# A change to a kernel

A Trainium2 kernel in raw Bass. Each change is traced through the code before it is run; then its result is given, and at the end why.

## The inputs

From the reference program:

~~~python
kernel_name = 'mk_prb_d2_jaxref_r8_26be14'
~~~

The reference program's inputs, by name, type and shape:

~~~text
L0_attn_x: float32 [32, 256, 128]
L0_attn_Wq: float32 [128, 128]
L0_attn_bq: float32 [128]
L0_attn_Wk: float32 [128, 128]
L0_attn_bk: float32 [128]
L0_attn_Wv: float32 [128, 128]
L0_attn_bv: float32 [128]
L0_attn_Wo: float32 [128, 128]
L0_attn_bo: float32 [128]
L0_ffn_gate_w: float32 [8, 128]
L0_ffn_wg: float32 [8, 128, 176]
L0_ffn_wu: float32 [8, 128, 176]
L0_ffn_wd: float32 [8, 176, 128]
L0_ffn_swg: float32 [128, 352]
L0_ffn_swu: float32 [128, 352]
L0_ffn_swd: float32 [352, 128]
L1_attn_Wq: float32 [128, 128]
L1_attn_bq: float32 [128]
L1_attn_Wk: float32 [128, 128]
L1_attn_bk: float32 [128]
L1_attn_Wv: float32 [128, 128]
L1_attn_bv: float32 [128]
L1_attn_Wu: float32 [128, 128]
L1_attn_bu: float32 [128]
L1_attn_Wo: float32 [128, 128]
L1_attn_bo: float32 [128]
L1_attn_scale: float32 [128]
L1_ffn_w_router: float32 [8, 128]
L1_ffn_w1: float32 [8, 128, 512]
L1_ffn_b1: float32 [8, 512]
L1_ffn_w2: float32 [8, 512, 128]
L1_ffn_b2: float32 [8, 128]
~~~

## The kernel

This version passes the check below. Parts that the changes do not touch are left out, as marked.

~~~python
import itertools
from contextlib import ExitStack
import concourse.bass as bass
import numpy as np
from concourse import mybir
from concourse.alu_op_type import AluOpType as ALU
F32 = mybir.dt.float32
I32 = mybir.dt.int32
BF16 = mybir.dt.bfloat16
F32R = mybir.dt.float32r
ACT = mybir.ActivationFunctionType
AX = mybir.AxisListType.X
P = 128
B, S, C = 32, 256, 128
TOK = B * S
NT = TOK // P
GT = 4
NG = NT // GT
ST = 16
NS = NT // ST
GPS = ST // GT
E = 8
K = 2
SLOTS = 256
HALF = SLOTS // P
SUB = 2 * HALF
NHALVES = (K * TOK - E) // SLOTS + E
NTILES = (NHALVES + 1) // 2
REGION = TOK + SLOTS
DUMMY = E * REGION
NDUMMY = 2 * NTILES - K * TOK // SLOTS
ROW = C + 4
TOK2, FIRST, GATE = C, C + 1, C + 2
TRASH = K * TOK
# ... lines 35 to 38 left out
ROWTILES = P // 32
# ... lines 40 to 47 left out
NARROW = 32
F1 = 512
NC1 = F1 // P
W0COLS = 2 * F0P + 2 * C
W1COLS = F1 + NC1 * C + NC1 + C
LN_EPS = 1e-5
RMS_EPS = 1e-8
# ... lines 55 to 61 stand in the diff
          {1: (0, 1, 2, 3), 3: (4, 5), 4: (6, 7), **{n - 3: (n,) for n in range(8, 16)}})
# ... lines 63 to 69 left out
     13: (3, ("", "a", "b", "c")), 14: (3, ("d", "e", "f", "")), 15: (3, ("", "g", "h", "i")), 16: (3, ("j", "", "", ""))},
# ... lines 71 to 103 stand in the diff
    return sum(len(g) for s, g in LOGITS[layer].items() if s < step)
# ... lines 105 to 111 left out
    return sum(has_sums(m, n) for m in range(layer + 1) for n in range(STEPS1) if m < layer or n <= step)
# ... lines 113 to 116 left out
    blocks = {
        "ident": np.eye(P),
        "before": p[:, None] < p[None, :],
        "causal": 0.5 * (p[:, None] <= p[None, :]),
        "heads0": p[:, None] // D0 == p[None, :] // D0,
        "heads1": 0.5 * (p[:, None] // D1 == p[None, :] // D1),
# ... lines 123 to 134 left out
    return np.concatenate([b.astype(np.float32) for b in blocks.values()], axis=1), at
# ... lines 136 to 140 left out
        self.e, self.sem, self.n = engine, sem, 0
# ... lines 142 to 145 left out
def build(nc, t, out):
    const_np, at = constants()
    with ExitStack() as ctx:
        pe, dve, act, pool, sp = nc.tensor, nc.vector, nc.scalar, nc.gpsimd, nc.sync
        def sb(name, shape, dt=F32):
# ... lines 151 to 157 stand in the diff
        xT_at = nc.sbuf_base + -nc.sbuf_base % 64
        xT = nc.alloc_sbuf_tensor_at("xT", [P, NT, P], F32, offset=xT_at)
# ... lines 160 to 166 stand in the diff
        ones = sb("ones", [P, P])
# ... lines 168 to 183 left out
        less, tmp, place, tmp2 = (c[:, 0:ST, :] for c in cells)
# ... lines 185 to 191 stand in the diff
        tiles_f = sb("tiles_f", [P, NG + 2, E])
        full_i, full_f = sb("full_i", [P, E], I32), sb("full_f", [P, E])
        before = [sb(f"before{i}", [P, NG + 1, 8 + E]) for i in range(2)]
        tiles_sum = sb("tiles_sum", [P, NG + 1])
# ... lines 196 to 203 stand in the diff
        address = [sb(f"address{i}", [P, 2, HALF], I32) for i in range(NSIDE)]
        sums_t = sb("sums_t", [P, 3 * P])
        v_heads = [sb(f"v_heads{i}", [P, GT, ROWTILES, HEADS32 + 1, D1]) for i in range(2)]
        def const(name):
            a, n = at[name]
# ... lines 209 to 215 stand in the diff
# ... lines 216 to 226 left out
        rows = [[a0(f"rows{i}", [P, ST, ROW]) for i in range(NS)]]
# ... lines 228 to 236 left out
        pads = a0("pads", [P, E, HALF, ROW])
# ... lines 238 to 244 left out
        a1 = plan_of("a1")
# ... lines 246 to 253 stand in the diff
        uo1 = [a1(f"uo{i}", [P, 512]) for i in range(2)]
        u1 = [a1(f"u{1 - i}", [P, 512]) for i in range(2)][::-1]
        kh1 = [[a1(f"kh{i}{s}", [P, 512]) for s in range(HEADS32)] for i in range(2)]
        th1 = [a1(f"th{i}", [P, 512]) for i in range(2)]
# ... lines 258 to 263 stand in the diff
        x_hi = [ex(f"x_hi{i}", [P, 512], F32R) for i in range(2)]
        x_lo = [ex(f"x_lo{i}", [P, 512], F32R) for i in range(2)]
        tile_out = [ex(f"tile_out{i}", [P, SUB, C]) for i in range(NOUT)]
        w_hi = [ex(f"w_hi{i}", [P, 2, 512], F32R) for i in range(2)]
# ... lines 268 to 276 stand in the diff
        w_lo = [[nc.alloc_sbuf_tensor_at(f"ex_w_lo{layer}{i}", [P, 2, (W0COLS, W1COLS)[layer]], F32R, offset=a)
                 for i, a in enumerate(places)] for layer, places in enumerate(stage_at)]
        pair = [ctx.enter_context(nc.psum_tensor(f"pair{i}", [P, 1024], F32)) for i in range(4)]
        bank = [pair[i // 2][:, 512 * (i % 2):512 * (i % 2 + 1)] for i in range(8)]
        x_dma = [sem(f"x_dma{g}") for g in range(NG)]
        const_dma, small_dma, out_dma = sem("const_dma"), sem("small_dma"), sem("out_dma")
# ... lines 283 to 288 stand in the diff
        var_ready, rstd_ready, shift_ready, rows_ready = sem("var_ready"), sem("rstd_ready"), sem("shift_ready"), sem("rows_ready")
        tr_done, xT_ready = sem("tr_done"), sem("xT_ready")
        sums_done, sums_here = sem("sums_done"), sem("sums_here")
        logits_done, logits_here, chosen, shifted = sem("logits_done"), sem("logits_here"), sem("chosen"), sem("shifted")
        exps_here, ranks_done, ranks_read = sem("exps_here"), sem("ranks_done"), sem("ranks_read")
        placed, planned = sem("placed"), sem("planned")
        table_made, table_done = sem("table_made"), sem("table_done")
        send_dma = [sem(f"send_dma{i}") for i in range(NS)]
        q0_done, kv0_done, q0_exp, k0_exp, v0_ready = sem("q0_done"), sem("kv0_done"), sem("q0_exp"), sem("k0_exp"), sem("v0_ready")
        q0_ready, k0_ready, state0_done, kvT0_ready = sem("q0_ready"), sem("k0_ready"), sem("state0_done"), sem("kvT0_ready")
        mix0_done, mix0_ready, y0_done, x_att = sem("mix0_done"), sem("mix0_ready"), sem("y0_done"), sem("x_att")
# ... lines 300 to 309 stand in the diff
        q1_exp, k1_exp, v1_tanh, u1_tanh = sem("q1_exp"), sem("k1_exp"), sem("v1_tanh"), sem("u1_tanh")
        q1_max, k1_max, q1_ready, v1_ready, u1_ready, kh1_ready = sem("q1_max"), sem("k1_max"), sem("q1_ready"), sem("v1_ready"), sem("u1_ready"), sem("kh1_ready")
        kt_done, ktok_ready, state1_done, kv1_ready = sem("kt_done"), sem("ktok_ready"), sem("state1_done"), sem("kv1_ready")
        en_done, en_copied, en_pool, en_dve, av_done = sem("en_done"), sem("en_copied"), sem("en_pool"), sem("en_dve"), sem("av_done")
# ... lines 314 to 319 left out
        by_token = back[0:TRASH, :].rearrange("(s p k) c -> p s (k c)", p=P, k=K)
        def Xg(g):
            return X[:, GT * g:GT * g + GT, :]
        def xTg(g):
# ... lines 324 to 343 stand in the diff
            for g in range(GPS):
                load_x(g)
            sp.wait_ge(weight0_dma, 16)
# ... lines 347 to 370 stand in the diff
                    if n == layer * EARLY_TILES:
# ... lines 372 to 395 stand in the diff
# ... lines 396 to 559 left out
            def rows_to_columns(layer, n, b):
                i = layer * NTILES + n
                if n >= 1:
# ... lines 563 to 569 stand in the diff
                    wh, wl = w_hi[i % 2][:, h, c0:c0 + P], w_lo[i // NTILES][i % NSTAGE][:, h, c0:c0 + P]
# ... lines 571 to 632 left out
            def next_layer_read(n):
                if n in EX_COLUMNS:
# ... lines 635 to 640 stand in the diff
# ... lines 641 to 681 left out
            def energies(e, s):
                i = 2 * e + s
                if i == 0:
# ... lines 685 to 691 stand in the diff
                    tok = slice(tile * P, (tile + 1) * P)
# ... lines 693 to 707 left out
# ... lines 708 to 714 stand in the diff
                        m = pe.matmul(bank[3][32 * j:32 * j + 32, tile * P:(tile + 1) * P],
                                      v_heads[e % 2][:, tile, j, s:s + 2, :].rearrange("p s d -> p (s d)"), en1[j // 2][i % 2][:, c:c + P],
                                      start=False, stop=(s == HEADS32 - 1 and tile == GT - 1), skip_group_check=True)
                m.then_inc(av_done, 1)
# ... lines 719 to 796 left out
        def vector_program():
# ... lines 798 to 815 left out
            def shifts(layer, g):
                a = GT * g
                dve.wait_ge(rstd_ready, layer * NG + g + 1)
                dve.scalar_tensor_tensor(shift[:, a:a + GT], moments[:, a:a + GT, 0], -1.0, rstd[:, a:a + GT], ALU.mult, ALU.mult).then_inc(shift_ready, 1)
# ... lines 820 to 824 left out
                own(dve.tensor_tensor(tmp[:], tmp[:], over_j(const("first")), ALU.mult))
# ... lines 826 to 834 left out
                own(dve.tensor_tensor(tmp[:], tmp[:], over_j(const("first")), ALU.mult))
# ... lines 836 to 854 left out
            def slots(layer, s):
                own(dve.tensor_tensor(tmp[:], place[:], m1[:], ALU.mult))
# ... lines 857 to 864 stand in the diff
# ... lines 865 to 867 left out
                own(dve.tensor_tensor(p2[:], e2[:], p1[:], ALU.mult))
# ... lines 869 to 877 stand in the diff
                begin, mine, end, part = (c[:] for c in cells)
# ... lines 879 to 902 left out
                own(dve.tensor_tensor(part, mine, const("first").unsqueeze(1).to_broadcast([P, NG + 1, E]), ALU.mult))
# ... lines 904 to 911 left out
                dve.tensor_scalar(spread[:, 1, :], ident[:, 0:80], tile_of[:, 1:2], None, ALU.mult).then_inc(table_made, 1)
# ... lines 913 to 921 stand in the diff
                s, names = ROUTE[layer].get(step, NO_ROUTE)
# ... lines 923 to 941 left out
                dve.tensor_copy(before_bf[:], const("before"))
# ... lines 943 to 1029 left out
            def split_weights(layer, n):
# ... lines 1031 to 1034 left out
                dve.tensor_tensor(w_lo[layer][i % NSTAGE][:, 0:k, 0:u], stage[layer][i % NSTAGE][:, 0:k, 0:u], w_hi[i % 2][:, 0:k, 0:u].bitcast(F32), ALU.subtract).then_inc(w_lo_here, 1)
            def split_rows(layer, n, b):
                i = layer * NTILES + n
# ... lines 1038 to 1052 stand in the diff
                dve.tensor_tensor(gate, gate1, gate2, ALU.add)
                dve.scalar_tensor_tensor(address[i % NSIDE][:], other, 0.0, r[:, :, :, TOK2], ALU.not_equal, ALU.add).then_inc(side_ready, 1)
# ... lines 1055 to 1064 left out
            def weigh1(n):
                i = NTILES + n
                o = tile_out[i % NOUT]
# ... lines 1068 to 1084 stand in the diff
                m = dve.memset(hid[i][1][:], 0.0)
# ... lines 1086 to 1088 left out
            for n in range(NTILES + 1):
                if n + 1 < NTILES:
# ... lines 1091 to 1102 stand in the diff
                for name in EX_ROUTE.get(n, ""):
# ... lines 1104 to 1121 left out
            def state1(g):
                dve.wait_ge(state1_done, g + 1)
                dve.tensor_tensor(blocks(kv1[g % 2][:]), blocks(bank[2][:, 0:2 * P]),
                                  const("heads1").unsqueeze(1).to_broadcast([P, 2, P]), ALU.mult).then_inc(kv1_ready, 1)
            def mask_energies(e, s):
                i = 2 * e + s
# ... lines 1128 to 1135 stand in the diff
                    dve.wait_ge(y1_done, e - 1)
# ... lines 1137 to 1142 left out
            def add_attention1(y):
                r = rms[:, y % 2, :, :]
                dve.wait_ge(y1_done, y + 1)
                for i in range(GT):
# ... lines 1147 to 1152 stand in the diff
                if 0 <= x < NG:
# ... lines 1154 to 1167 left out
                if new:
# ... lines 1169 to 1175 stand in the diff
                    statistics(1, n)
# ... lines 1177 to 1184 left out
            for n in range(NTILES + 1):
                if n >= 2:
                    weigh1(n - 2)
                if n + 1 < NTILES:
# ... lines 1189 to 1200 stand in the diff
            for dst, src in ((gates[:], t["gates"]), (cols[:], t["cols"]), (bias_raw[:], t["bias"]), (pad_addresses[:], t["pad_addresses"])):
# ... lines 1202 to 1330 left out
            def gelu(n, c):
# ... lines 1332 to 1336 left out
                for h in range(halves(n)):
# ... lines 1338 to 1357 stand in the diff
                if n < NTILES:
# ... lines 1359 to 1368 stand in the diff
# ... lines 1369 to 1414 left out
            for step in range(LEAD, STEPS1):
                g, e, y = step - LEAD, step - LEAD - 1, step - LEAD - 2
                new, old, last = 0 <= g < NG, 0 <= e < NG, 0 <= y < NG
                if new:
# ... lines 1419 to 1425 stand in the diff
# ... lines 1426 to 1428 left out
                if last:
# ... lines 1430 to 1436 stand in the diff
# ... lines 1437 to 1452 left out
            for n in range(NTILES):
# ... lines 1454 to 1461 left out
# ... lines 1462 to 1468 stand in the diff
            act.wait_ge(out_dma, 16 * NG)
        def pool_program():
# ... lines 1471 to 1473 left out
            def inverse_deviation(layer, g, groups=1):
                a, n = GT * g, GT * groups
                pool.wait_ge(var_ready, layer * NG + g + groups)
                pool.tensor_tensor(rstd[:, a:a + n], variance[:, a:a + n], minus_half[:, 0:n], ALU.pow).then_inc(rstd_ready, groups)
            def send(layer, s, a, b):
                if a == 0:
# ... lines 1480 to 1487 stand in the diff
            pool.wait_ge(small_dma, NSMALL * 16)
            pool.tensor_copy(pads[:, 0:NDUMMY, :, TOK2], pad_addresses[:, E:NPAD, :]).then_inc(pads_made, 1)
# ... lines 1490 to 1496 stand in the diff
                    send(0, sends[0], sends[1], (sends[1] + sends[2]) // 2)
# ... lines 1498 to 1518 stand in the diff
                pool.affine_select(out=blocks(en1[1][i % 2][:]), in_=blocks(en1[1][i % 2][:]), pattern=[[0, 8], [1, P]], compare_op=ALU.is_ge,
                                   fill=0.0, base=0, channel_multiplier=-1).then_inc(en_pool, 1)
# ... lines 1521 to 1523 left out
            for step in range(LEAD, STEPS1):
                e, y = step - LEAD - 1, step - LEAD - 2
                old, last = 0 <= e < NG, 0 <= y < NG
                sends = SENDS[1].get(step)
# ... lines 1528 to 1549 stand in the diff
        scalar_program()
        pool_program()
def kernel(**inputs):
# ... lines 1553 to 1555 left out
    def padded(a, n):
        return np.concatenate([a, np.zeros((*a.shape[:-1], n - a.shape[-1]), a.dtype)], axis=-1)
# ... lines 1558 to 1568 left out
    arrays = {
# ... lines 1570 to 1576 stand in the diff
# ... lines 1577 to 1592 left out
~~~

## The check

Each version is built for the chip and then run in the instruction-level simulator with its race detector on. The run must end, and the outputs must be finite and agree with the reference within bounds. A version can fail by a data race, a semaphore race, a deadlock, NaN or inf, wrong values, a read of memory that it has not written, or a refusal by the build. The simulator fills memory that was never written with NaN and refuses most reads of bytes that still belong to an earlier tile. The race detector takes semaphore waits and drains, with what follows from them, as order. Queue order serves between TensorE's matmuls and transposes, except in the row-tile case below; on another engine it does not order a compute instruction's write after an earlier compute instruction's read, whatever the distance. It also counts as data races, when nothing orders them, two engines on one PSUM bank and 32-partition quadrant, reads included; two matmuls from different row tiles of one tiling mode into one bank and quadrant; and two Pool instructions in which different Q7 cores both read or both write the same 16 partitions, the cores being counted from each operand's start partition. A wait on an engine's compute instruction covers its earlier compute instructions. Most reads of SBUF or PSUM bytes last written under another tensor's name are refused, padding included.

## Change 1, to the kernel above

~~~diff
--- before.py
+++ after.py
@@ -55,7 +55,7 @@
 GATE_EPS = 1e-20
 BIG = 3.0e38
 STATS = ({0: (0, 1, 2, 3), 1: (4, 5), 2: (6, 7), 3: (8, 9), 4: (10,), 5: (11,), 6: (12,), 7: (13, 14), 8: (15,)},
-         {n - 5: (n,) for n in range(8, 16)})
+         {n - 5: (n,) for n in range(11, 16)})
 COLUMNS = ({s + 1: g for s, g in STATS[0].items()},
            {1: (0, 1, 2, 3), 2: (4, 5), 3: (6, 7), **{n - 4: (n,) for n in range(8, 16)}})
 LOGITS = ({s + (2 if s else 1): g for s, g in STATS[0].items()},
@@ -71,33 +71,35 @@
 )
 NO_ROUTE = (0, ("", "", "", ""))
 SENDS = ({3 * i + 5 + j: (i, 11 * j, min(11 * j + 11, 32)) for i in range(4) for j in range(3)},
-         {2: (0, 0, 6), 3: (0, 6, 12), 4: (0, 12, 17), 5: (0, 17, 22), 6: (0, 22, 27), 7: (0, 27, 32),
-          8: (1, 0, 7), 9: (1, 7, 14), 10: (1, 14, 20), 11: (1, 20, 26), 12: (1, 26, 32),
-          13: (2, 0, 7), 14: (2, 7, 14), 15: (2, 14, 20), 16: (2, 20, 26), 17: (2, 26, 32),
-          18: (3, 0, 4), 19: (3, 4, 8), 20: (3, 8, 14)})
-SENDS_LAST = {0: (3, 14, 24), 1: (3, 24, 28), 2: (3, 28, 32)}
-EARLY = 5
+         {2: (0, 0, 8), 3: (0, 8, 16), 4: (0, 16, 20), 5: (0, 20, 24), 8: (0, 24, 26), 9: (0, 26, 28), 10: (0, 28, 32),
+          11: (1, 0, 7), 12: (1, 7, 14), 13: (1, 14, 21), 14: (1, 21, 28), 15: (1, 28, 32),
+          16: (2, 0, 7), 17: (2, 7, 14), 18: (2, 14, 18), 19: (2, 18, 22), 20: (2, 22, 28)})
+SENDS_LAST = {0: ((2, 28, 32), (3, 0, 8)), 1: ((3, 8, 16),), 2: ((3, 16, 22),), 3: ((3, 22, 27),), 4: ((3, 27, 32),)}
+EARLY = 6
 EARLY_TILES = (4 * (EARLY + 1) - 7) // 2
 EARLY_SUPER = EARLY // GPS
 LEAD = 2
 STEPS0 = NG + LEAD + 2
 STEPS1 = NG + LEAD + 3
+DVE_MASKS = NG - 2
 NSTAGE, NIN, NOUT, NJOIN, NSIDE = 4, 4, 4, 3, 6
-EX_JOIN = {2 * g + 12: g for g in range(11)}
-EX_STATS = {2 * g + 14: g for g in range(8)}
-EX_RSTD = {19: 0, 27: 4}
-EX_SHIFT = {24: (0, 1, 2, 3), 34: (4, 5, 6, 7)}
-EX_ROWS = {25: 0, 27: 1, 29: 2, 30: 3}
-EX_COLUMNS = {26: 0, 28: 1, 30: 2, 31: 3}
-EX_LOGITS, EX_EXPS, EX_RANKS = 32, 34, 35
-EX_ROUTE = {33: "ab", 34: "c", 35: "de", 36: "fgh"}
+EX_STATS = {12: 0, 14: 1, 16: 2, 19: 3, 21: 4, 24: 5, 26: 6, 29: 7, 31: 8, 34: 9, 36: 10}
+EX_SHIFT = {22: (0, 1, 2, 3), 33: (4, 5, 6, 7)}
+EX_ROWS = {23: 0, 24: 1, 25: 2, 26: 3}
+EX_COLUMNS = {24: 0, 25: 1, 26: 2, 27: 3}
+EX_LOGITS, EX_EXPS, EX_RANKS = 28, 30, 31
+EX_ROUTE = {29: "ab", 30: "c", 31: "de", 32: "fgh"}
+EX_RSTD = {4: (0, 1, 2, 3), 8: (4, 5, 6, 7), 10: (8, 9, 10)}
+GATHERS = {4: (11, 0, 4), 5: (11, 4, 8), 6: (12, 0, 8), 7: (13, 0, 8), 8: (14, 0, 8), 9: (15, 0, 8)}
 LAST_JOIN = {max(2 * g + 9, 2 * EARLY + 9 + g): g for g in range(14)}
 LAST_ADD = {n + 2: g for n, g in LAST_JOIN.items() if g < 13}
-LAST_STORE = {n + 4: g for n, g in LAST_JOIN.items() if g < 12}
+LAST_STORE = {n + 4: g for n, g in LAST_JOIN.items() if n + 4 < NTILES}
 def last_tile(layer, g):
     return min(2 * max(g, EARLY * layer) + 5, NTILES - 1)
 def halves(n):
     return 1 if n % NTILES == NTILES - 1 and NHALVES % 2 else 2
+def masked_by_dve(e):
+    return e >= DVE_MASKS
 def columns_before(layer, step):
     return sum(len(g) for s, g in COLUMNS[layer].items() if s < step)
 def logits_before(layer, step):
@@ -151,7 +153,8 @@
             return ctx.enter_context(nc.sbuf_tensor(name, shape, dt))
         def sem(name):
             return ctx.enter_context(nc.semaphore(name))
-        sent = nc.dram_tensor("sent", (DUMMY + NDUMMY * SLOTS, ROW), F32, kind="Internal").ap()
+        sent = [nc.dram_tensor(f"sent{n}", (DUMMY + NDUMMY * SLOTS, (C, ROW)[n]), F32, kind="Internal").ap() for n in range(2)]
+        outs = nc.dram_tensor("outs", (DUMMY + NDUMMY * SLOTS, C), F32, kind="Internal").ap()
         padding = nc.dram_tensor("padding", (E * SLOTS, ROW), F32, kind="Internal").ap()
         back = nc.dram_tensor("back", (TRASH + 2 * NPAD * SLOTS, C), F32, kind="Internal").ap()
         X = sb("X", [P, NT, C])
@@ -160,7 +163,7 @@
         place_of_xT = sb("place_of_xT", [P, NT * P + 16])
         consts = sb("consts", [P, const_np.shape[1]])
         w_attn1 = sb("w_attn1", [P, 5 * C])
-        gates = sb("gates", [P, 2, C])
+        gates = sb("gates", [P, 2, NARROW])
         cols = sb("cols", [P, 4])
         bo1 = sb("bo1", [P, C])
         ones_bf = sb("ones_bf", [P, P], BF16)
@@ -185,7 +188,8 @@
         logit = [sb(f"logit{i}", [P, ST, E]) for i in range(2)]
         choice_bf = sb("choice_bf", [P, ST, E], BF16)
         best, second, z, p1, p2, den, e2, sl, sl2 = (sb(f"gatev{i}", [P, ST]) for i in range(9))
-        slot_i = [sb(f"slot{k}", [P, NS, ST], I32) for k in range(K)]
+        slot_i = [[sb(f"slot{n}{k}", [P, NS, ST], I32) for k in range(K)] for n in range(2)]
+        gates_tok = sb("gates_tok", [P, K, NT])
         scan = [sb(f"scan{i}", [P, 8 + ST, E]) for i in range(2)]
         ends = sb("ends", [P, NG + 1, E])
         tiles_i = sb("tiles_i", [P, NG + 1, E], I32)
@@ -196,8 +200,8 @@
         past = sb("past", [P, 1 + (NG + 1) * E])
         tile_of = sb("tile_of", [P, 3])
         spread = sb("spread", [P, 2, 80])
-        tile_first = [sb(f"tile_first{n}", [P, 2 * NTILES]) for n in range(2)]
-        table_i = [sb(f"table_i{n}", [P, 2, 2 * NTILES], I32) for n in range(2)]
+        tile_first = sb("tile_first", [P, 2 * NTILES])
+        table_i = [sb(f"table_i{n}", [P, NTILES, 4], I32) for n in range(2)]
         starts_i = [sb(f"starts_i{n}", [P, E], I32) for n in range(2)]
         rms = sb("rms", [P, 2, 4, GT])
         gate_t = [sb(f"gate_t{i}", [P, 4, 2, HALF]) for i in range(NSIDE)]
@@ -209,7 +213,7 @@
             return consts[:, a:a + n]
         ident = const("ident")
         wo1s = w_attn1[:, 4 * C:5 * C]
-        ARENA = 104 * 1024
+        ARENA = 105 * 1024 + 704
         arena = nc.sbuf_base
         arena += -arena % 64
         fence = sb("arena", [P, (ARENA + 64) // 4])
@@ -246,8 +250,8 @@
         rows1 = [a1("rows1", [P, ST, ROW])]
         a1("gap1", [P, 2 * W1COLS - ST * ROW])
         rows1 = [*rows1, *[a1(f"rows{i}", [P, ST, ROW]) for i in (3, 2)][::-1]]
-        k1 = a1("k", [P, 512])
-        a1("gap", [P, NSTAGE * 2 * W0COLS + NIN * SUB * ROW - 2 * W1COLS - 2 * ST * ROW - 512])
+        tile_in1 = [a1("tile_in1", [P, SUB, ROW])]
+        a1("gap", [P, NSTAGE * 2 * W0COLS + NIN * SUB * ROW - 2 * W1COLS - 2 * ST * ROW - SUB * ROW])
         q1 = [a1(f"q{i}", [P, 512]) for i in range(2)]
         e1 = [a1(f"e{i}", [P, 512]) for i in range(2)]
         sq1 = a1("sq", [P, 512])
@@ -258,6 +262,7 @@
         ktok1 = a1("ktok", [P, 2 * P])
         kv1 = [a1(f"kv{i}", [P, 2 * P]) for i in range(2)]
         en1 = [[a1(f"en{half}{i}", [P, 1024]) for i in range(2)] for half in range(2)]
+        k1 = a1("k", [P, 512])
         ex = plan_of("ex")
         stage0 = [ex(f"stage{i}", [P, 2, W0COLS]) for i in range(NSTAGE)]
         tile_in = [ex(f"tile_in{i}", [P, SUB, ROW]) for i in range(NIN)]
@@ -268,9 +273,10 @@
         hid = [[ex(f"hid{i}{c}", [P, 512]) for c in range(NC1)] for i in range(2)]
         gate_s = [ex(f"gate_s{i}", [P, 512]) for i in range(2)]
         b2o = ex("b2o", [P, 2, C])
-        ex("gap", [P, 1024])
+        ex("gap", [P, 1024 + 512])
         joined = [ex(f"joined{i}", [P, GT, K, C]) for i in range(NJOIN)]
         rows.append([ex("rows0", [P, ST, ROW])] + rows1)
+        tile_in = [tile_in, [ex(f"tile_in1{i}", [P, SUB, ROW]) for i in range(NIN - 1)] + tile_in1]
         stage_at = ([arena + i * 8 * W0COLS for i in range(NSTAGE)], [xT_at + i * 20 * P * 4 for i in range(3)] + [arena])
         stage1 = [nc.alloc_sbuf_tensor_at(f"ex_stage1{i}", [P, 2, W1COLS], F32, offset=a) for i, a in enumerate(stage_at[1])]
         stage = (stage0, stage1)
@@ -283,6 +289,7 @@
         weight0_dma, weight1_dma = sem("weight0_dma"), sem("weight1_dma")
         w0_hi_here, w0_lo_here, xT_hi_here, xT_lo_here = sem("w0_hi_here"), sem("w0_lo_here"), sem("xT_hi_here"), sem("xT_lo_here")
         consts1_made = sem("consts1_made")
+        zeros_made, empty_dma = sem("zeros_made"), sem("empty_dma")
         dummy_dma, padding_dma, tails_dma = sem("dummy_dma"), sem("padding_dma"), sem("tails_dma")
         dve_own, act_own, pool_own = sem("dve_own"), sem("act_own"), sem("pool_own")
         consts_made, pads_made = sem("consts_made"), sem("pads_made")
@@ -300,10 +307,12 @@
         sg_done, su_done, sh_tanh, sh_s_ready, sh_ready = sem("sg_done"), sem("su_done"), sem("sh_tanh"), sem("sh_s_ready"), sem("sh_ready")
         in_dma = [sem(f"in_dma{i}") for i in range(NIN)]
         stage_dma = [sem(f"stage_dma{i}") for i in range(NSTAGE)]
+        put_dma = [sem(f"put_dma{i}") for i in range(NOUT)]
         ret_dma = [sem(f"ret_dma{i}") for i in range(NOUT)]
         w_hi_here, w_lo_here, x_hi_here, x_lo_here = sem("w_hi_here"), sem("w_lo_here"), sem("x_hi_here"), sem("x_lo_here")
         xt_done, up_done, act_done, hid_ready = sem("xt_done"), sem("up_done"), sem("act_done"), sem("hid_ready")
         down_done, side_ready, out_ready = sem("down_done"), sem("side_ready"), sem("out_ready")
+        gathered_dma = [sem(f"gathered_dma{i}") for i in range(NJOIN)]
         joined_dma = [sem(f"joined_dma{i}") for i in range(NJOIN)]
         x_joined = sem("x_joined")
         q1_done, k1_done, v1_done, u1_done = sem("q1_done"), sem("k1_done"), sem("v1_done"), sem("u1_done")
@@ -324,20 +333,24 @@
             return xT[:, GT * g:GT * g + GT, :]
         def flat(ap):
             return ap.rearrange("p a b -> p (a b)")
+        def flat_heads(ap):
+            return ap[:].rearrange("p i n s d -> p (i n s d)").rearrange("p (a b) -> p a b", b=C)
         def blocks(ap, b=P):
             return ap.rearrange("p (a b) -> p a b", b=b)
         def returns(i):
-            return HALF * halves(i)
+            return halves(i) * (1 if i < NTILES else HALF)
+        def results_dma(i):
+            return (put_dma, ret_dma)[i // NTILES][i % NOUT]
         def returned(i):
-            return 16 * sum(returns(j) for j in range(i % NOUT, i + 1, NOUT))
+            return 16 * sum(returns(j) for j in range(i % NOUT, i + 1, NOUT) if j // NTILES == i // NTILES)
         def results_back(engine, i):
             for j in range(i - NOUT + 1, i + 1):
-                engine.wait_ge(ret_dma[j % NOUT], returned(j))
+                engine.wait_ge(results_dma(j), returned(j))
         def load_results(engine, n):
-            layer, g = n // NG, n % NG
+            g = n % NG
             if n >= NJOIN:
                 engine.wait_ge(x_joined, n - NJOIN + 1)
-            engine.dma_start(joined[n % NJOIN][:].rearrange("p s k c -> p s (k c)"), by_token[:, GT * g:GT * (g + 1), :]).then_inc(joined_dma[n % NJOIN], 16)
+            engine.dma_start(joined[n % NJOIN][:].rearrange("p s k c -> p s (k c)"), by_token[:, GT * g:GT * (g + 1), :]).then_inc(joined_dma[g % NJOIN], 16)
         def sync_program():
             def load_x(g):
                 sp.dma_start(Xg(g), x_in[:, GT * g:GT * (g + 1), :]).then_inc(x_dma[g], 16)
@@ -347,24 +360,37 @@
             for g in range(GPS, NG):
                 load_x(g)
             sp.wait_ge(pads_made, 1)
-            sp.dma_start(sent[DUMMY:DUMMY + NDUMMY * SLOTS, :].rearrange("(n p) c -> p n c", p=P),
-                         pads[:, 0:NDUMMY, :, :].rearrange("p n s c -> p (n s) c")).then_inc(dummy_dma, 16)
+            for n in range(2):
+                sp.dma_start(sent[n][DUMMY:DUMMY + NDUMMY * SLOTS, :].rearrange("(n p) c -> p n c", p=P),
+                             pads[:, 0:NDUMMY, :, 0:(C, ROW)[n]].rearrange("p n s c -> p (n s) c")).then_inc(dummy_dma, 16)
             sp.wait_ge(pads_made, 2)
             sp.dma_start(padding.rearrange("(n p) c -> p n c", p=P),
                          pads[:].rearrange("p n s c -> p (n s) c")).then_inc(padding_dma, 16)
+            def load_pair(ap, most):
+                return nc.values_load_multi_w_load_instructions(
+                    ap, engines=[mybir.EngineType.SP], min_val=0, max_val=most,
+                    skip_runtime_bounds_check_because="the table holds rows of tiles and numbers of experts, made on the chip")[1]
+            def put_results(n, *first):
+                for h in range(halves(n)):
+                    sp.dma_start(outs[bass.ds(first[h], SLOTS), :].rearrange("(p s) c -> p s c", p=P),
+                                 tile_out[n % NOUT][:, HALF * h:HALF * (h + 1), :]).then_inc(put_dma[n % NOUT], 16)
+            sp.wait_ge(zeros_made, 1)
+            empty = outs.rearrange("(p n r) c -> p n (r c)", p=P, r=4)
+            for n in range(0, empty.shape[1], 17):
+                sp.dma_start(empty[:, n:n + 17, :], flat(flat_heads(v_heads[1])[:, 0:GT, :]).unsqueeze(1).to_broadcast([P, 17, 4 * C])).then_inc(empty_dma, 16)
+            places = []
             for layer in range(2):
+                width = (C, ROW)[layer]
                 sp.wait_ge(planned, layer + 1)
                 sp.wait_ge(padding_dma, 16)
                 for e in range(E):
                     r = sp.value_load(starts_i[layer][0:1, e:e + 1], min_val=0, max_val=DUMMY - SLOTS)
-                    sp.dma_start(sent[bass.ds(r, SLOTS), :].rearrange("(p s) c -> p s c", p=P),
-                                 padding[e * SLOTS:(e + 1) * SLOTS, :].rearrange("(p s) c -> p s c", p=P)).then_inc(tails_dma, 16)
+                    sp.dma_start(sent[layer][bass.ds(r, SLOTS), :].rearrange("(p s) c -> p s c", p=P),
+                                 padding[e * SLOTS:(e + 1) * SLOTS, 0:width].rearrange("(p s) c -> p s c", p=P)).then_inc(tails_dma, 16)
                 if layer == 1:
-                    for s in range(NS - 1):
+                    for s in range(EARLY_SUPER + 1):
                         sp.wait_ge(send_dma[s], SEND16 * 2)
                     sp.wait_ge(u1_done, NG)
-                    sp.wait_ge(kt_done, NG)
-                    sp.wait_ge(kh1_ready, NG)
                 ncols = (W0COLS, W1COLS)[layer]
                 for n in range(NTILES):
                     i = layer * NTILES + n
@@ -372,24 +398,30 @@
                         for s in range(NS):
                             sp.wait_ge(send_dma[s], SEND16 * (layer + 1))
                         sp.wait_ge(tails_dma, 16 * E * (layer + 1))
-                        sp.wait_ge(dummy_dma, 16)
+                        sp.wait_ge(dummy_dma, 32)
                     if i - NIN >= 0:
                         sp.wait_ge(xt_done, i - NIN + 1)
-                        sp.wait_ge(side_ready, i - NIN + 1)
-                    for h in range(2):
-                        first = sp.value_load(table_i[layer][0:1, 1, 2 * n + h:2 * n + h + 1], min_val=0, max_val=DUMMY + (NDUMMY - 1) * SLOTS)
-                        sp.dma_start(tile_in[i % NIN][:, HALF * h:HALF * (h + 1), :],
-                                     sent[bass.ds(first, SLOTS), :].rearrange("(p s) c -> p s c", p=P)).then_inc(in_dma[i % NIN], 16)
+                        if i - NIN >= NTILES:
+                            sp.wait_ge(side_ready, i - NIN - NTILES + 1)
+                    firsts = load_pair(table_i[layer][0:1, n, 0:2], DUMMY + (NDUMMY - 1) * SLOTS)
+                    for h, first in enumerate(firsts):
+                        sp.dma_start(tile_in[i // NTILES][i % NIN][:, HALF * h:HALF * (h + 1), 0:width],
+                                     sent[layer][bass.ds(first, SLOTS), :].rearrange("(p s) c -> p s c", p=P)).then_inc(in_dma[i % NIN], 16)
                     if i - NSTAGE >= 0:
                         sp.wait_ge(out_ready, i - NSTAGE + 1)
-                    for h in range(2):
-                        e = sp.value_load(table_i[layer][0:1, 0, 2 * n + h:2 * n + h + 1], min_val=0, max_val=E - 1)
+                    if i == NOUT:
+                        sp.wait_ge(empty_dma, 16 * len(range(0, empty.shape[1], 17)))
+                    if layer == 0:
+                        places.append(firsts)
+                        if n >= NOUT:
+                            put_results(n - NOUT, *places[n - NOUT])
+                    for h, e in enumerate(load_pair(table_i[layer][0:1, n, 2:4], E - 1)):
                         sp.dma_start(stage[layer][i % NSTAGE][:, h, 0:ncols],
                                      t[f"experts{layer}"][bass.ds(e, 1), :, :].rearrange("a p n -> p (a n)")).then_inc(stage_dma[i % NSTAGE], 16)
                 if layer == 0:
-                    for g in range(len(EX_JOIN), NG):
-                        results_back(sp, last_tile(0, g))
-                        load_results(sp, g)
+                    for n in range(NTILES - NOUT, NTILES):
+                        sp.wait_ge(out_ready, n + 1)
+                        put_results(n, *places[n])
         def tensor_program():
             def transposes(layer, g, b):
                 i = layer * NG + g
@@ -563,7 +595,7 @@
                     pe.wait_ge(x_lo_here, i)
                 pe.wait_ge(in_dma[i % NIN], 32 * (i // NIN + 1))
                 for s in range(HALF * halves(n)):
-                    m = pe.transpose(bank[b][:, s * P:(s + 1) * P], tile_in[i % NIN][:, s, 0:C], ident)
+                    m = pe.transpose(bank[b][:, s * P:(s + 1) * P], tile_in[i // NTILES][i % NIN][:, s, 0:C], ident)
                 m.then_inc(xt_done, 1)
             def product(o, i, c0):
                 for h in range(halves(i)):
@@ -635,6 +667,8 @@
                     pe.wait_ge(xT_ready, NG + EX_COLUMNS[n] + 1)
                 if n == EX_LOGITS:
                     pe.wait_ge(logits_here, NG + GPS)
+                if n == EX_RANKS:
+                    pe.wait_ge(ranks_read, NS + 1)
             pe.wait_ge(mix0_ready, NG)
             rows_to_columns(0, 0, 6)
             for n in range(NTILES + 1):
@@ -685,7 +719,7 @@
                     pe.wait_ge(ranks_read, NS + 1)
                 if i >= 1:
                     pe.wait_ge(en_dve, i)
-                    pe.wait_ge(en_copied, i)
+                    pe.wait_ge(en_copied, min(i, 2 * DVE_MASKS))
                 pe.wait_ge(q1_ready, e + 1)
                 pe.wait_ge(kh1_ready, e + 1)
                 for tile in range(GT):
@@ -708,7 +742,7 @@
             def gather(e, s):
                 i = 2 * e + s
                 pe.wait_ge(en_dve, i + 1)
-                pe.wait_ge(en_pool, i + 1)
+                pe.wait_ge(en_pool, min(i + 1, 2 * DVE_MASKS))
                 for tile in range(GT):
                     for j in range(ROWTILES):
                         c = ((j % 2) * GT + tile) * P
@@ -857,8 +891,12 @@
                 own(dve.tensor_tensor(tmp2[:], place[:], m2[:], ALU.mult))
                 own(dve.tensor_reduce(sl[:], tmp[:], AX, ALU.add))
                 own(dve.tensor_reduce(sl2[:], tmp2[:], AX, ALU.add))
-                dve.tensor_copy(slot_i[0][:, s, :], sl[:])
-                own(dve.tensor_copy(slot_i[1][:, s, :], sl2[:]))
+                own(dve.tensor_copy(slot_i[layer][0][:, s, :], sl[:]))
+                m = dve.tensor_copy(slot_i[layer][1][:, s, :], sl2[:])
+                if layer == 0:
+                    m.then_inc(placed, 1)
+                else:
+                    own(m)
             def probabilities(layer, s):
                 dve.wait_ge(exps_here, layer * NS + s + 1)
                 own(dve.tensor_reduce(z[:], score[:], AX, ALU.add))
@@ -869,9 +907,14 @@
             def row_gates(layer, s):
                 own(dve.scalar_tensor_tensor(den[:], p1[:], GATE_EPS if layer == 0 else 0.0, p2[:], ALU.add, ALU.add))
                 own(dve.reciprocal(sl2[:], den[:]))
-                dve.tensor_copy(rows[layer][s][:, :, TOK2], const("twice")[:, ST * s:ST * s + ST])
-                own(dve.tensor_tensor(rows[layer][s][:, :, GATE], p1[:], sl2[:], ALU.mult))
-                dve.tensor_tensor(rows[layer][s][:, :, GATE + 1], p2[:], sl2[:], ALU.mult).then_inc(placed, 1)
+                if layer == 0:
+                    for k, p in enumerate((p1, p2)):
+                        m = dve.tensor_tensor(gates_tok[:, k, ST * s:ST * s + ST], p[:], sl2[:], ALU.mult)
+                    own(m)
+                else:
+                    dve.tensor_copy(rows[layer][s][:, :, TOK2], const("twice")[:, ST * s:ST * s + ST])
+                    own(dve.tensor_tensor(rows[layer][s][:, :, GATE], p1[:], sl2[:], ALU.mult))
+                    dve.tensor_tensor(rows[layer][s][:, :, GATE + 1], p2[:], sl2[:], ALU.mult).then_inc(placed, 1)
             def order_of_tiles(layer, s):
                 regions = const("regions").unsqueeze(1)
                 number = const("number")
@@ -913,9 +956,9 @@
             def tile_table(layer, s):
                 b = (0, 3)[layer]
                 dve.wait_ge(table_done, layer + 1)
-                dve.tensor_scalar(table_i[layer][:, 1, :], bank[b][:, 0:2 * NTILES], float(SLOTS), None, ALU.mult)
-                own(dve.tensor_copy(tile_first[layer][:], bank[b][:, 80:80 + 2 * NTILES]))
-                dve.tensor_scalar(table_i[layer][:, 0, :], tile_first[layer][:], -1.0, float(E), ALU.mult, ALU.add).then_inc(planned, 1)
+                dve.tensor_scalar(table_i[layer][:, :, 0:2], blocks(bank[b][:, 0:2 * NTILES], 2), float(SLOTS), None, ALU.mult)
+                own(dve.tensor_copy(tile_first[:], bank[b][:, 80:80 + 2 * NTILES]))
+                dve.tensor_scalar(table_i[layer][:, :, 2:4], blocks(tile_first[:], 2), -1.0, float(E), ALU.mult, ALU.add).then_inc(planned, 1)
             routing = {"a": first_choice, "b": without_first, "c": second_choice, "d": read_ranks, "e": scan_ranks,
                        "f": slots, "g": probabilities, "h": row_gates, "i": order_of_tiles, "j": tile_table}
             def route(layer, step, slot):
@@ -1038,15 +1081,15 @@
                 dve.wait_ge(x_hi_here, i + 1)
                 a = slice(0, SLOTS * halves(n))
                 dve.tensor_tensor(x_lo[i % 2][:, a], bank[b][:, a], x_hi[i % 2][:, a].bitcast(F32), ALU.subtract).then_inc(x_lo_here, 1)
-            def side(layer, n):
-                i = layer * NTILES + n
-                r = tile_in[i % NIN][:].rearrange("p (h s) c -> p h s c", h=2)
+            def side(n):
+                i = NTILES + n
+                r = tile_in[i // NTILES][i % NIN][:].rearrange("p (h s) c -> p h s c", h=2)
                 other, gate1, gate2, gate = (gate_t[i % NSIDE][:, k, :, :] for k in range(4))
-                mine = tile_first[layer][:, 2 * n:2 * n + 2].unsqueeze(2).to_broadcast([P, 2, HALF])
+                mine = tile_first[:, 2 * n:2 * n + 2].unsqueeze(2).to_broadcast([P, 2, HALF])
                 dve.wait_ge(in_dma[i % NIN], 32 * (i // NIN + 1))
-                if i >= NSIDE:
+                if n >= NSIDE:
                     j = i - NSIDE
-                    dve.wait_ge(ret_dma[j % NOUT], returned(j))
+                    dve.wait_ge(results_dma(j), returned(j))
                 own(dve.tensor_tensor(other, r[:, :, :, FIRST], mine, ALU.subtract))
                 dve.scalar_tensor_tensor(gate1, other, 0.0, r[:, :, :, GATE], ALU.is_equal, ALU.mult)
                 own(dve.scalar_tensor_tensor(gate2, other, 0.0, r[:, :, :, GATE + 1], ALU.not_equal, ALU.mult))
@@ -1068,17 +1111,26 @@
                 by_half = o[:].rearrange("p (h s) c -> p h s c", h=2)
                 b2 = stage[1][i % NSTAGE][:, :, F1 + NC1 * C + NC1:F1 + NC1 * C + NC1 + C]
                 gate = gate_t[i % NSIDE][:, 3, :, :].rearrange("p h s -> p (h s)")
-                dve.wait_ge(ret_dma[i % NOUT], returned(i - NOUT))
+                dve.wait_ge(results_dma(i - NOUT), returned(i - NOUT))
                 dve.wait_ge(down_done, i + 1)
                 own(dve.tensor_tensor(b2o[:], b2, bo1[:].unsqueeze(1).to_broadcast([P, 2, C]), ALU.add))
                 k = halves(n)
                 own(dve.tensor_tensor(by_half[:, 0:k], blocks(bank[5 + n % 2], C).rearrange("p (h s) c -> p h s c", h=2)[:, 0:k],
                                       b2o[:, 0:k].unsqueeze(2).to_broadcast([P, k, HALF, C]), ALU.add))
                 dve.tensor_tensor(o[:, 0:HALF * k], o[:, 0:HALF * k], gate[:, 0:HALF * k].unsqueeze(2).to_broadcast([P, HALF * k, C]), ALU.mult).then_inc(out_ready, 1)
-            def collect(layer, g):
-                n = layer * NG + g
+            def collect0(g):
+                dve.wait_ge(gathered_dma[g % NJOIN], 16 * GT * K * (g // NJOIN + 1))
+                for k in range(K):
+                    for j in range(GT):
+                        x, n = X[:, GT * g + j, :], GT * g + j
+                        m = dve.scalar_tensor_tensor(x, joined[g % NJOIN][:, j, k, :], gates_tok[:, k, n:n + 1], x, ALU.mult, ALU.add)
+                    if k == 0:
+                        own(m)
+                m.then_inc(x_joined, 1)
+            def collect1(g):
+                n = NG + g
                 j = joined[n % NJOIN]
-                dve.wait_ge(joined_dma[n % NJOIN], 16 * (n // NJOIN + 1))
+                dve.wait_ge(joined_dma[g % NJOIN], 16 * (g // NJOIN + 1))
                 own(dve.tensor_tensor(Xg(g), Xg(g), j[:, :, 0, :], ALU.add))
                 dve.tensor_tensor(Xg(g), Xg(g), j[:, :, 1, :], ALU.add).then_inc(x_joined, 1)
             for i in range(2):
@@ -1091,12 +1143,10 @@
                     split_weights(0, n + 1)
                     split_rows(0, n + 1, 6)
                 if n < NTILES:
-                    side(0, n)
-                if n < NTILES:
                     hidden0(n, 0)
                     hidden0(n, 1)
                 if n in EX_STATS:
-                    collect(0, EX_STATS[n])
+                    collect0(EX_STATS[n])
                     statistics(1, EX_STATS[n])
                 for g in EX_SHIFT.get(n, ()):
                     shifts(1, g)
@@ -1128,8 +1178,10 @@
                 dve.wait_ge(en_done, i + 1)
                 if i >= 2:
                     dve.wait_ge(av_done, i - 1)
-                dve.tensor_tensor(blocks(en1[0][i % 2][:]), blocks(pair[2][:]),
-                                  const("causal").unsqueeze(1).to_broadcast([P, 8, P]), ALU.mult).then_inc(en_dve, 1)
+                for half in range(2 if masked_by_dve(e) else 1):
+                    m = dve.tensor_tensor(blocks(en1[half][i % 2][:]), blocks(pair[2 + half][:]),
+                                          const("causal").unsqueeze(1).to_broadcast([P, 8, P]), ALU.mult)
+                m.then_inc(en_dve, 1)
             def gated(e):
                 dve.wait_ge(av_done, 2 * (e + 1))
                 if e >= 2:
@@ -1147,6 +1199,8 @@
                     m = dve.scalar_tensor_tensor(X[:, GT * y + i, :], bank[2][:, i * C:(i + 1) * C], r[:, 3, i:i + 1],
                                                  X[:, GT * y + i, :], ALU.mult, ALU.add)
                 m.then_inc(x_new, 1)
+            for g in EX_RSTD[10]:
+                shifts(1, g)
             for step in range(LEAD, STEPS1):
                 g, e, y, x = (step - LEAD - i for i in range(4))
                 new, old, last = 0 <= g < NG, 0 <= e < NG, 0 <= y < NG
@@ -1169,7 +1223,7 @@
                     units1(g)
                 route(1, step, 1)
                 for n in STATS[1].get(step, ()):
-                    collect(0, n)
+                    collect0(n)
                 if new:
                     state1(g)
                 for n in STATS[1].get(step, ()):
@@ -1189,12 +1243,12 @@
                     split_weights(1, n + 1)
                     split_rows(1, n + 1, 4)
                 if n < NTILES:
-                    side(1, n)
+                    side(n)
                 if n in LAST_ADD:
-                    collect(1, LAST_ADD[n])
+                    collect1(LAST_ADD[n])
             weigh1(NTILES - 1)
             for g in range(len(LAST_ADD), NG):
-                collect(1, g)
+                collect1(g)
         def scalar_program():
             own = Chain(act, act_own)
             act.dma_start(consts[:], t["consts"]).then_inc(const_dma, 16)
@@ -1338,20 +1392,17 @@
                     of_half = slice(SLOTS * h, SLOTS * (h + 1))
                     m = act.activation(hid[n % 2][c][:, of_half], bank[c][:, of_half], ACT.Gelu, bias=stage[1][i % NSTAGE][:, h, b1:b1 + 1])
                 m.then_inc(act_done, 1)
-            def weigh0(i):
+            def results0(i):
                 if i >= NOUT:
-                    act.wait_ge(ret_dma[i % NOUT], returned(i - NOUT))
-                act.wait_ge(side_ready, i + 1)
+                    act.wait_ge(results_dma(i - NOUT), returned(i - NOUT))
                 act.wait_ge(down_done, i + 1)
-                for s in range(HALF * halves(i)):
-                    m = act.activation(tile_out[i % NOUT][:, s, :], bank[7][:, s * C:(s + 1) * C], ACT.Copy,
-                                       scale=gate_t[i % NSIDE][:, 3, s // HALF, s % HALF:s % HALF + 1])
-                m.then_inc(out_ready, 1)
+                a = slice(0, SLOTS * halves(i))
+                act.activation(flat(tile_out[i % NOUT][:])[:, a], bank[7][:, a], ACT.Copy).then_inc(out_ready, 1)
             split_weights(0, 0)
             split_rows(0, 0, 6)
             for n in range(NTILES + 1):
                 if n >= 2:
-                    weigh0(n - 2)
+                    results0(n - 2)
                 if n + 1 < NTILES:
                     split_weights(0, n + 1)
                     split_rows(0, n + 1, 6)
@@ -1359,10 +1410,7 @@
                     silu(n, 0)
                     silu(n, 1)
                 else:
-                    weigh0(n - 1)
-                if n in EX_JOIN:
-                    results_back(act, last_tile(0, EX_JOIN[n]))
-                    load_results(act, EX_JOIN[n])
+                    results0(n - 1)
                 if n in EX_COLUMNS:
                     columns(1, EX_COLUMNS[n], 6)
                 if n in EX_ROWS:
@@ -1419,7 +1467,7 @@
                     minus_exp(q1_done, g, 0, e1[0], q1_max, q1_exp)
                 if last:
                     squares(y)
-                if old:
+                if old and not masked_by_dve(e):
                     copy_energies(e, 0)
                 if has_sums(1, step):
                     keep_sums(1, step, 0 if last else P, P * (1 + len(LOGITS[1].get(step, ()))))
@@ -1430,7 +1478,7 @@
                     totals(y)
                 if step in LOGITS[1]:
                     keep_logits(1, step)
-                if old:
+                if old and not masked_by_dve(e):
                     copy_energies(e, 1)
                 if new:
                     queries1(g)
@@ -1462,7 +1510,7 @@
                 if n in LAST_STORE:
                     store(LAST_STORE[n])
             for g in range(len(LAST_STORE), NG):
-                if g + 2 < NG:
+                if len(LAST_JOIN) <= g + 2 < NG:
                     results_back(act, NTILES + last_tile(1, g + 2))
                     load_results(act, NG + g + 2)
                 store(g)
@@ -1480,8 +1528,8 @@
                     pool.wait_ge(placed, layer * NS + s + 1)
                 for jk in range(a, b):
                     j, k = jk // K, jk % K
-                    pool.indirect_dma_start(out=sent, out_offset=bass.IndirectOffsetOnAxis(ap=slot_i[k][:, s, j:j + 1], axis=0),
-                                            in_=rows[layer][s][:, j, :], in_offset=None).then_inc(send_dma[s], 16)
+                    pool.indirect_dma_start(out=sent[layer], out_offset=bass.IndirectOffsetOnAxis(ap=slot_i[layer][k][:, s, j:j + 1], axis=0),
+                                            in_=rows[layer][s][:, j, 0:(C, ROW)[layer]], in_offset=None).then_inc(send_dma[s], 16)
             for n in STATS[0][0]:
                 inverse_deviation(0, n)
             own(pool.memset(pads[:], 0.0))
@@ -1490,7 +1538,8 @@
             for n in STATS[0][1]:
                 inverse_deviation(0, n)
             for i in range(2):
-                pool.memset(v_heads[i][:], 0.0)
+                m = pool.memset(v_heads[i][:], 0.0)
+            m.then_inc(zeros_made, 1)
             for step in range(LEAD, STEPS0):
                 sends = SENDS[0].get(step)
                 if sends:
@@ -1498,21 +1547,31 @@
                 for n in STATS[0].get(step, ()):
                     inverse_deviation(0, n)
                 if step == LEAD:
-                    pool.wait_ge(dummy_dma, 16)
+                    pool.wait_ge(dummy_dma, 32)
                     pool.tensor_copy(pads[:, :, :, TOK2], pad_addresses[:, 0:E, :]).then_inc(pads_made, 1)
                 if sends:
                     send(0, sends[0], (sends[1] + sends[2]) // 2, sends[2])
-            def give_back(layer, n):
-                i = layer * NTILES + n
+            def gather(g, a=0, b=GT * K):
+                if a == 0:
+                    results_back(pool, last_tile(0, g))
+                    if g >= NJOIN:
+                        pool.wait_ge(x_joined, g - NJOIN + 1)
+                for jk in range(a, b):
+                    j, k = jk // K, jk % K
+                    n = GT * g + j
+                    pool.indirect_dma_start(out=joined[g % NJOIN][:, j, k, :], out_offset=None, in_=outs,
+                                            in_offset=bass.IndirectOffsetOnAxis(ap=slot_i[0][k][:, n // ST, n % ST:n % ST + 1], axis=0)).then_inc(gathered_dma[g % NJOIN], 16)
+            def give_back(n):
+                i = NTILES + n
                 pool.wait_ge(out_ready, i + 1)
-                pool.wait_ge(side_ready, i + 1)
+                pool.wait_ge(side_ready, n + 1)
                 for s in range(returns(i)):
                     pool.indirect_dma_start(out=back, out_offset=bass.IndirectOffsetOnAxis(ap=address[i % NSIDE][:, s // HALF, s % HALF:s % HALF + 1], axis=0),
                                             in_=tile_out[i % NOUT][:, s, :], in_offset=None).then_inc(ret_dma[i % NOUT], 16)
-            for n in range(NTILES):
-                give_back(0, n)
-                if n in EX_RSTD:
-                    inverse_deviation(1, EX_RSTD[n], GPS)
+            for g in range(len(EX_STATS)):
+                gather(g)
+                if g in EX_RSTD:
+                    inverse_deviation(1, EX_RSTD[g][0], len(EX_RSTD[g]))
             def mask_energies(e, s):
                 i = 2 * e + s
                 pool.wait_ge(en_copied, i + 1)
@@ -1528,22 +1587,24 @@
                 cut = [sends[1] + (sends[2] - sends[1]) * i // 3 for i in range(4)] if sends else None
                 if sends:
                     send(1, sends[0], cut[0], cut[1])
-                if old:
+                if old and not masked_by_dve(e):
                     mask_energies(e, 0)
                 if sends:
                     send(1, sends[0], cut[1], cut[2])
-                if old:
+                if old and not masked_by_dve(e):
                     mask_energies(e, 1)
                 if last:
                     roots(y)
                 if sends:
                     send(1, sends[0], cut[2], cut[3])
+                if step in GATHERS:
+                    gather(*GATHERS[step])
                 for n in STATS[1].get(step, ()):
                     inverse_deviation(1, n)
             for n in range(NTILES):
-                if n in SENDS_LAST:
-                    send(1, *SENDS_LAST[n])
-                give_back(1, n)
+                for sends in SENDS_LAST.get(n, ()):
+                    send(1, *sends)
+                give_back(n)
         sync_program()
         tensor_program()
         vector_program()
@@ -1570,7 +1631,7 @@
         "x": i["L0_attn_x"].reshape(TOK, C),
         "consts": constants()[0],
         "pad_addresses": np.broadcast_to(padding_addresses(), (P, NPAD, HALF)),
-        "gates": np.stack([padded(i["L0_ffn_gate_w"].T, C), padded(i["L1_ffn_w_router"].T, C)], axis=1),
+        "gates": np.stack([padded(i["L0_ffn_gate_w"].T, NARROW), padded(i["L1_ffn_w_router"].T, NARROW)], axis=1),
         "cols": np.stack([i["L0_attn_bq"], i["L1_attn_scale"], i["L1_attn_bq"], i["L1_attn_bk"]], axis=1),
         "bias": padded_rows(np.concatenate([bias, bias], axis=0), P),
         "w0": np.concatenate([*(i[f"L0_attn_W{n}"].T for n in "qkv"), padded(i["L0_ffn_swg"], FSP), padded(i["L0_ffn_swu"], FSP),
~~~

### Trace

**1. The hunks.**
- Constants: `STATS[1]` holds only groups 11 to 15. `SENDS[1]` and `SENDS_LAST` are re-spread, `EARLY` is 6, the `EX_*` steps change, and `GATHERS` and `DVE_MASKS = 14` are new.
- DRAM: `sent` splits into a C-wide and a ROW-wide tensor; `outs` is new.
- SBUF: `gates` narrows, `slot_i` exists per layer, `gates_tok` is new, `tile_first` is single, `table_i` is [P,36,4]. `ARENA` grows, `k1` moves to the end of a1, `tile_in1` takes its place, three ex `tile_in1{i}` are added, the ex gap gains 512.
- Semaphores: `zeros_made`, `empty_dma`, `put_dma`, `gathered_dma`. `side_ready` and `ret_dma` become layer 1 only.
- SP: fills `outs` with zeros, loads table pairs, puts layer-0 results; the `kt_done` and `kh1_ready` waits leave.
- PE: `tile_in` indexed by layer, a wait on `ranks_read`, capped `en_copied` and `en_pool`.
- DVE: `collect0`, gates kept per token, both masks for e >= 14.
- ACT: `results0`, no layer-0 joins, skipped energy copies. Pool: `gather`, layer-1 `give_back`, `EX_RSTD` by gather.

**2. Numbers.** NTILES = 36, NHALVES = 71, REGION = 8448, DUMMY = 67584, NDUMMY = 8. `outs` has 69632 rows. The largest `first` is 67584 + 7*256, and adding 256 rows gives 69632: inside.

**3. Arena space.** In words after `stage0`: tile_in 2112, x_hi 1024, x_lo 1024, tile_out 2048, w_hi 2048, hid 4096, gate_s 1024, b2o 256, gap 1536, joined 3072, rows0 2112, new tile_in 1584. The sum is 21936. ARENA is 108224 B = 27056 words, leaving 5120 for 8*W0COLS, so W0COLS may be 640. Its value depends on `F0P`, which is left out, so this total is conditional. The printed growth elsewhere is 1728 - 768 + 512 + 512 - 288 = 1696 B; the SBUF total cannot be formed.

**4. Do the moved a1 tensors hit `joined`?** `tile_in1` (528 words) replaces k's 512, and the gap subtracts 528 instead, so `q1` stays put. `k1` lengthens a1 by 512; the ex gap grows by 512 and moves `joined` the same distance. Gathers 11 to 15 during attention stay clear if they were clear before.

**5. Are the removed `kt_done` and `kh1_ready` waits needed?** They protected old `k1`, which overlapped the old tile buffers. Layer-1 loads now target three buffers past `rows0` and a1 `tile_in1`, a reserved place. Stage 3 at `arena` covers 2312 words: rows1 plus gap1. `EARLY_SUPER + 1` = 2 waits for sends 0 and 1, so rows1 is free. The other stages lie in xT, behind `u1_done`. Rows 2 and 3 lie beyond word 2312 and before `tile_in1`. Closed.

**6. Early tiles.** Groups 0 to 6 give 7168 rows; with eight open halves at least 21 are full, so `EARLY_TILES` = 10 needs 20. Supers 0 and 1 cover groups 0 to 7. The body of `order_of_tiles` is left out.

**7. Send coverage.** Super 0: 0-8-16-20-24-26-28-32. Super 1: 0-7-14-21-28-32. Super 2: 0-7-14-18-22-28, then 28-32. Super 3: 0-8-16-22-27-32. All are complete. Can the late sends deadlock? The last stands before `give_back(4)`, behind tiles 0 to 3, while SP needs them only at tile 10. No cycle.

**8. Zero fill.** The shape gives 69632/512 = 136 = 8*17, so eight DMAs. `v_heads` has five dimensions; the slice s:s+2 fills 32 output partitions, so D1 is 16, and with HEADS32 = 2 a row holds 768 words = 6*128, of which 512 are read. Both memsets precede `zeros_made`. SP waits for `empty_dma` 128 at i = 4, before the first put. Stage 4 is issued later still, so layer 1 writes `v_heads[1]` only after the fill. Closed.

**9. Puts.** At n = 4, SP waits `out_ready` 1 and puts tile 0. The last four are put after `out_ready` n+1. ACT overwrites a slot after `results_dma(i - NOUT)`. A full tile adds 32, tile 35 adds 16, and `returned` counts exactly that. Tile j+4 is put only after ACT saw tile j's full count, so increments do not mix. `weigh1(0)` waits for tile 32's put through `put_dma[0]`: correct array. For layer 1, 36 % 4 = 0 and counts restart on `ret_dma`.

**10. Gathers.** Each group adds 8*16 = 128; `collect0` waits 128*(g//3+1). Gather 3 waits `x_joined` 1, so the slot and semaphore have been consumed. `results_back(pool, last_tile(0,0)=5)` covers tiles 2 to 5, with earlier ones through slot reuse. `collect0(0)` is at n = 12; tile 5 is put at i = 9. `EX_RSTD[4]` waits for statistics 0 to 3, the last at n = 19, and needs gather 3, already issued. `EX_RSTD[8]` needs group 7 at n = 29, gather 7 issued. `EX_RSTD[10]` needs group 10 at n = 36, and 36 is in `range(NTILES + 1)`. Gather 15 at step 9 needs `x_joined` 13, given at step 7. No cycle.

**11. Does a gather race with later puts to `outs`?** Its indices are `slot_i[0]`, rows whose tiles are done; later puts write other rows. The AP names all of `outs`, however. Layer-1 scatters name all of `sent` while SP reads early tiles, which suggests actual rows are compared, though that is a write side. Whether a gather's read is treated likewise is not printed. A residual risk.

**12. Row order and arithmetic.** Load and put both use "(p s) c", so row p*2+s returns to its place. `collect0` adds gate times result; `own(m)` after k = 0 orders the second addition into X. `placed` comes from `slots` in layer 0, whose preceding copy is awaited. Is `sl2` overwritten too early? `probabilities` has `own(...tensor_reduce(z...))` between the copy and the reciprocal, which covers the earlier read. `gates_tok` ends with `own(m)`.

**13. Layer-1 joins.** First load n = 16 uses `joined[1]` after `x_joined` 14, the consumer of group 13. n = 17 and 18 wait 15 and 16. `joined_dma[g % 3]` is matched in `collect1`. `LAST_JOIN` is 21..33 and 35, 14 distinct keys; `LAST_STORE` holds g = 0..10. The tail stores 11 to 15 and loads 14 and 15 only.

**14. `side` and tile reuse.** `side_ready` counts n+1 in layer 1. SP at i = 40 waits `xt_done` 37 and `side_ready` 1. Layer 0 reads only columns 0:C, which its loads write; layer 1 loads all of ROW. `dummy_dma` is awaited at 32 by both Pool and SP, matching two DMAs.

**15. Masks.** For e = 14, i = 28: DVE waits `en_done` 29 and `av_done` 27, so Pool's mask of i = 26 is finished, since that gather waited for it. The single `en_dve` increment follows both halves. PE's caps are 28, reached by e = 13. Step for step, ACT and Pool skip the same e. The scale in `copy_energies` is left out; "causal" supplies 0.5.

**16. `ranks_read` on PE at n = 31.** DVE reads ranks in slot "de" of n = 31, after `collect0(8)`, whose gather needs tile 21. SP puts tile 21 at i = 25. DVE needs no PE work beyond n = 31 for that read, unless the left-out call site places the wait ahead of the n = 31 products; the neighbouring waits are of the same kind.

**17. SP registers.** `places` keeps row values for four tiles. About ten values are live; the register allocation is not printed.

**18. Weighing.** No printed fault was found. The riskiest new access is Pool's indirect read of `outs` beside SP's puts, closed by `results_back(pool, last_tile(0, g))` together with distinct rows. Next come register life on SP and space. The forecast is a pass.

Verdict before the run: it passes the check (chance of passing: 72 in 100).

### Result

The version passed the check. It also gave the right result on a Trainium2 chip.

## Why change 1 passed

A near version deadlocked:

~~~text
DeadlockException: Deadlock detected!
simulate(): machine quiescent with 1 timeline(s) still parked — deadlock:
  Core 0: ACT is stuck at I-16028 (EventSemaphore, just after kernel.py:1498): out_dma (Sem118) is 240 and must be >= 256. Everything found on this core that adds to it has run; ACT I-16027 (DMACopy, kernel.py:1498) is the last in program order.
~~~

From that version to this one:

~~~diff
--- before.py
+++ after.py
@@ -94,5 +94,5 @@
 LAST_JOIN = {max(2 * g + 9, 2 * EARLY + 9 + g): g for g in range(14)}
 LAST_ADD = {n + 2: g for n, g in LAST_JOIN.items() if g < 13}
-LAST_STORE = {n + 4: g for n, g in LAST_JOIN.items() if g < 12}
+LAST_STORE = {n + 4: g for n, g in LAST_JOIN.items() if n + 4 < NTILES}
 def last_tile(layer, g):
     return min(2 * max(g, EARLY * layer) + 5, NTILES - 1)
@@ -1511,5 +1511,5 @@
                     store(LAST_STORE[n])
             for g in range(len(LAST_STORE), NG):
-                if g + 2 < NG:
+                if len(LAST_JOIN) <= g + 2 < NG:
                     results_back(act, NTILES + last_tile(1, g + 2))
                     load_results(act, NG + g + 2)
~~~

The easiest place to break was the output schedule at the end of layer 1. `EARLY = 6` gives group 11 the join step max(2*11+9, 2*6+9+11) = 32, so its store key is 36. The loop is `for n in range(NTILES)` with NTILES = 36, so key 36 is never reached.

The near version kept `g < 12`. It entered group 11 under that dead key, and the tail `range(len(LAST_STORE), NG)` began at 12. Group 11 was stored in neither place. Fifteen stores gave 15*16 = 240, while `act.wait_ge(out_dma, 16 * NG)` asks for 256: the message's two numbers.

The filter `n + 4 < NTILES` keeps groups 0 to 10 (last key 35). The tail now covers 11 to 15, so there are sixteen stores. Because the tail starts earlier, `len(LAST_JOIN) <= g + 2 < NG` limits its loads to groups 14 and 15. With the old test, g = 11 would load group 13 again, already loaded at step 35 (not run).

In the kernel before the change, `EARLY = 5` put group 11 at join step 31 and store step 35, within the loop. The rule comes from the code's own counts, and the message confirms it.

The trace in hindsight. The forecast was right. Step 13 decided it: it lists `LAST_STORE` as g = 0..10, a tail that stores 11 to 15, and tail loads of 14 and 15 only. It stopped short of multiplying sixteen stores by 16 against the final wait on `out_dma`, and step 18 named the indirect read of `outs` as the riskiest access instead. The result settles the open doubts of steps 3, 11, 16 and 17: space, the gather beside later puts, the place of the `ranks_read` wait, and register life on SP. Steps 3 and 16 rested on left-out lines; step 17's "About ten values" was an estimate.

To carry over. When a constant shifts a schedule held in a dictionary, check that every key is reached by the loop that reads it, and that the tail starting at `len(...)` of that dictionary takes up exactly the remaining groups, for stores and for loads alike.
